# A change to a kernel

A Trainium2 kernel in raw Bass. Each change is traced through the code before it is run; then its result is given, and at the end why.

## The inputs

The reference program's inputs, by name, type and shape:

~~~text
x: float32 [6250, 128]
src: int32 [106250]
dst: int32 [106250]
edge_attr_128: float32 [106250, 128]
L0_gnn_phm_rule: float32 [4, 4, 4]
L0_gnn_W: float32 [4, 32, 32]
L0_gnn_bias: float32 [128]
L0_gnn_beta: float32 []
L1_gnn_W: float32 [128, 128]
L1_gnn_a: float32 [64]
~~~

## The kernel

This version passes the check below. Parts that the changes do not touch are left out, as marked.

~~~python
import concourse.bass as bass
from concourse import mybir
from contextlib import ExitStack
F32 = mybir.dt.float32
BF16 = mybir.dt.bfloat16
I32 = mybir.dt.int32
ALU = mybir.AluOpType
ACT = mybir.ActivationFunctionType
P = 128
def sweep(eng, count, unroll, stages, reach=2, until=None):
    def static_step(s):
        for lag, stage in stages:
            if 0 <= s - lag < count:
                stage(s - lag, (s - lag) % unroll, (s - lag) // unroll)
    turns = (count - 1) // unroll
    first = -(-(max(lag for lag, _ in stages) + reach) // unroll)
    for s in range(first * unroll):
        static_step(s)
    with eng.Fori(first, turns) as i:
        for u in range(unroll):
            for lag, stage in stages:
                stage(i * unroll + (u - lag), (u - lag) % unroll, i if u >= lag else i - 1)
    for s in range(turns * unroll, until or count + max(lag for lag, _ in stages)):
        static_step(s)
def straight(count, stages):
    for s in range(count + max(lag for lag, _ in stages)):
        for lag, stage in stages:
            if 0 <= s - lag < count:
                stage(s - lag)
def apart(eng):
    eng.nop(nofuse=True)
def later(item, n):
    return not isinstance(item, int) or item >= n
def gnn_kernel(nc, x_in, src_in, dst_in, ea_in, rule_in, w0_in, bias_in, beta_in, w1_in, a_in, out):
    N, D = x_in.shape
    E = src_in.shape[0]
    PH = rule_in.shape[0]
    DB = D // PH
    HD = a_in.shape[0] // 2
    H = D // HD
    GB = 4
    GE = GB * P
    RING = 8
    NG = -(-E // (GE * RING)) * RING
    NB = NG * GB
    CT = -(-NB // P)
    FULL = E // P
    NT = -(-N // P)
    LAST = N - (NT - 1) * P
    NBAT = -(-NT // GB)
    TW = D + 2 * H
# ... lines 52 to 55 left out
    WIN = GE
    HALF = RING // 2
    OFF = 512
    WXB = 4
# ... lines 60 to 65 stand in the diff
        def sb(name, shape, dt=F32):
            return ctx.enter_context(nc.sbuf_tensor(name, shape, dt))
        def sem(name):
            return ctx.enter_context(nc.semaphore(name))
# ... lines 70 to 77 stand in the diff
        iota_f = sb("iota_f", [P, P])
        group_pick = sb("group_pick", [P, P])
        head_mask = sb("head_mask", [P, H])
        head_spread = sb("head_spread", [H, D])
# ... lines 82 to 87 stand in the diff
        phm_neg = sb("phm_neg", [P, D])
        spare = sb("spare", [1, 1])
        rule_rep = sb("rule_rep", [P, PH, PH])
# ... lines 91 to 94 left out
        w1_aug = sb("w1_aug", [P, TW])
        a_col = sb("a_col", [P, 2])
        a_heads = sb("a_heads", [P, 2 * H])
        flag_b = sb("flag_b", [P, CT, P], BF16)
        blk_f = sb("blk_f", [P, CT, 3])
        blk_pair = sb("blk_pair", [P, 2, CT])
        blk_i = sb("blk_i", [2 * CT, P], I32)
        blk_row = sb("blk_row", [1, 2, CT * P], I32)
        packed = sb("packed", [1, CT * P // GB], I32)
# ... lines 104 to 125 stand in the diff
        acc = sb("acc", [P, 2, N + WIN])
        h_rows = acc[:, 0, 0:NBAT * GE].rearrange("p (b t d) -> p b t d", b=NBAT, d=D)
# ... lines 128 to 134 stand in the diff
        scale = sb("scale", [P, RING])
        carried = sb("carried", [P, 2])
# ... lines 137 to 143 stand in the diff
        logit_v = sb("logit_v", [P, GB * H])
        logit = sb("logit", [P, WGT, GB * H])
        logit_d = sb("logit_d", [P, 2, GB * H])
        dst_i, src_i = (over(b).bitcast(I32) for b in (pos, fin))
        down, around = over(elu_e)[:, 0, :], over(elu_e)[:, 1, :]
        dst_f, src_f, start_f = (over(b) for b in (aggT, hT, seg_max))
        sums = ctx.enter_context(nc.psum_tensor("sums", [P, 2, 2, WIN], F32))
        shift_psum = sums[:, 1, 0, :]
        wgt_psum = sums[:, 1, 1, :]
        head_wgt = sums[:, 1, 0, 0:GB * H]
        head_run = sums[0:H, 1, 1, :]
# ... lines 155 to 160 stand in the diff
        prev_psum = bank[3][:, GE - 2 * CT:GE - CT]
        LDX = 7
        const_ready = sem("const_ready")
# ... lines 164 to 167 left out
        shifts_made = sem("shifts_made")
        weights_in = sem("weights_in")
        x_loaded = sems("x_loaded", LDX)
# ... lines 171 to 177 stand in the diff
        src_out = sem("src_out")
        key_T = sem("key_T")
        key_out = sem("key_out")
# ... lines 181 to 209 left out
        mid_h = sem("mid_h")
        mid_hT_psum = sem("mid_hT_psum")
        mid_hT = sem("mid_hT")
# ... lines 213 to 219 stand in the diff
        fin_neg = sem("fin_neg")
        fin_exp = sem("fin_exp")
        fin_cut = sem("fin_cut")
        fin_above = sem("fin_above")
        fin_sum = sem("fin_sum")
        fin_out = sem("fin_out")
        out_stored = sems("out_stored", 4)
        def layer_sems(k):
# ... lines 228 to 235 stand in the diff
                headed=sem(f"headed{k}"),
                added=sem(f"added{k}"),
                scanned=sem(f"scanned{k}"),
# ... lines 239 to 242 left out
                onehots=sem(f"onehots{k}"),
                onehotsT=sem(f"onehotsT{k}"),
                spread=sem(f"spread{k}"),
                targets=sem(f"targets{k}"),
                logits=sem(f"logits{k}"),
# ... lines 248 to 253 left out
        L0, L1 = layer_sems(0), layer_sems(1)
        TABLE_BANKS = ((0, GB), (GB, CT))
        W_DMA = 3 + 2 * PH + H
        self_res = sem("self_res")
        packed_ready = sem("packed_ready")
        def sweep_edges(eng, stages, until=None):
            sweep(eng, NG, RING, stages, reach=RING, until=until)
# ... lines 261 to 297 left out
        def offsets(eng, g):
            word = eng.value_load(packed[0:1, bass.ds(g, 1)], min_val=0, max_val=(WIN - P) * (1 + OFF + OFF * OFF))
            parts = (word % OFF, word // OFF % OFF, word // (OFF * OFF))
            return [0] + [nc.s_assert_within(eng.snap(x), 0, WIN - P, skip_runtime_bounds_check_because=
                                             "9 bits each, made by a min with WIN - P") for x in parts]
        @block.sync
        def _(sp):
            step = (NT - 1) // (LDX - 1)
# ... lines 306 to 311 left out
            ct = CT - 1
# ... lines 313 to 324 left out
            def store_h(b):
                t, r = extent(b)
                wait_row_batch(sp, b)
                if t == 1:
                    sp.dma_start(h_dram[b * GE:N, :], h_rows[0:r, b, 0, :]).then_inc(h_stored, 16)
# ... lines 330 to 347 left out
            sp.dma_start(meta_g[:, 0:HALF, 0:GB], meta[:, 0:HALF, 0:GB]).then_inc(first_src, 16)
            for b in (7, 6, 9, 8, 11, 10, 12):
                store_h(b)
            def load_lists(g, s, use, k):
                half = slice(s, s + HALF)
                if later(g, RING):
                    sp.wait_ge(k["onehots"], g - (RING - HALF))
                    apart(sp)
                    if k is L0:
                        for q in range(HRING):
                            sp.wait_ge(k["gathered"][q], 64 * (2 * use - (s < HALF)))
# ... lines 359 to 363 left out
                sp.dma_start(meta_g[:, half, :], meta[:, bass.ds(g, HALF), :]).then_inc(k["listed"][s // HALF], 16)
            def load_flags(g, s, k, rows):
                if later(g, RING):
                    sp.wait_ge(k["dropped"], g - (RING - HALF))
                    apart(sp)
                run = flag_dram[bass.ds(g * GE, HALF * GE + 1)].rearrange("(a e) -> a e", a=1)
                sp.dma_start(flags[0:rows, s // HALF, :], run.to_broadcast([rows, HALF * GE + 1])
                             ).then_inc(k["flagged"][s // HALF], 16)
# ... lines 372 to 377 left out
            def load_rows(g, s, use):
                if later(g, RING):
                    sp.wait_ge(L0["multiplied"], g - (RING - 1))
                if isinstance(g, int) and (g + 1) * GE > E:
                    whole = (E - g * GE) // P
                    rest = E - g * GE - whole * P
# ... lines 384 to 387 left out
                    if rest > 0:
                        sp.dma_start(msg[0:rest, s, whole, 0:D], ea_in[E - rest:E, :]).then_inc(L0["loaded"][s], 16)
                else:
                    sp.dma_start(msg[:, s, :, 0:D],
                                 ea_in[bass.ds(g * GE, GE), :].rearrange("(b p) d -> p b d", p=P)
                                 ).then_inc(L0["loaded"][s], 16)
            def flags0(g, s, use):
                if s % HALF == 0:
# ... lines 396 to 403 stand in the diff
            sp.dma_start(flag_dram[ct * P * P:NB * P + P].rearrange("(c e) -> c e", e=P),
# ... lines 405 to 411 stand in the diff
            sp.dma_start(meta_g[:, 0:HALF, GB:2 * GB], meta[:, 0:HALF, GB:2 * GB]).then_inc(first_keys, 16)
            sp.wait_ge(flags_stored, 32)
# ... lines 414 to 419 stand in the diff
            load_lists(0, 0, 0, L1)
            def store_wx(b, u, use):
                sp.wait_ge(mid_wx, b + 1)
                if isinstance(b, int) and b == NBAT - 1:
                    sp.dma_start(wx_dram[b * GE:N, :], msg[0:LAST, u, 0, :]).then_inc(wx_stored[u], 16)
                else:
# ... lines 426 to 444 stand in the diff
            sweep_edges(sp, [(0, load1), (2, flags1)])
            def store_out(b):
                t, r = extent(b)
                sp.wait_ge(fin_out, b + 1)
                if t == 1:
                    sp.dma_start(out[b * GE:N, :], res[0:r, b % FIN, 0:D]).then_inc(out_stored[b % FIN], 16)
# ... lines 451 to 456 left out
        def loads0(g):
            if (g + 1) * GE <= E:
                return 1
            left = max(E - g * GE, 0)
            return (left >= P) + (left % P > 0)
        @block.gpsimd
        def _(pool):
            pool.memset(dst_i[:, CT - 1, :], NOWHERE).then_inc(pads_in, 1)
            pool.memset(src_i[:, CT - 1, :], 0).then_inc(pads_in, 1)
            pool.memset(over(elu_e)[:, 0:2, :], 0.0).then_inc(shifts_made, 1)
            pool.memset(ident[:, :], 0.0).then_inc(self_pool, 1)
# ... lines 468 to 472 left out
            pool.affine_select(out=ident[:, :], in_=ident[:, :], pattern=[[-1, P]], compare_op=ALU.not_equal,
                               fill=1.0, base=0, channel_multiplier=1).then_inc(self_pool, 1)
            pool.affine_select(out=group_pick[:, :].rearrange("p (g b) -> p g b", b=GB),
                               in_=group_pick[:, :].rearrange("p (g b) -> p g b", b=GB),
                               pattern=[[-GB, P // GB], [0, GB]], compare_op=ALU.not_equal,
                               fill=1.0, base=0, channel_multiplier=1).then_inc(self_pool, 1)
            pool.affine_select(out=head_pick[:, :], in_=head_pick[:, :], pattern=[[-HD, H]], compare_op=ALU.not_equal,
                               fill=1.0, base=0, channel_multiplier=1).then_inc(self_pool, 1)
            pool.affine_select(out=head_mask[:, :], in_=head_mask[:, :], pattern=[[-HD, H]], compare_op=ALU.is_ge,
                               fill=0.0, base=0, channel_multiplier=1).then_inc(self_pool, 1)
            pool.affine_select(out=head_spread[:, :], in_=head_spread[:, :], pattern=[[1, D]], compare_op=ALU.is_ge,
                               fill=0.0, base=0, channel_multiplier=-HD).then_inc(self_pool, 1)
            pool.wait_ge(shifts_made, 1)
            pool.affine_select(out=down, in_=down, pattern=[[-1, P]], compare_op=ALU.not_equal,
                               fill=1.0, base=1, channel_multiplier=1).then_inc(shifts_made, 1)
            pool.affine_select(out=around, in_=around, pattern=[[P, P]], compare_op=ALU.not_equal,
                               fill=1.0, base=1 - P, channel_multiplier=1).then_inc(shifts_made, 1)
            pool.wait_ge(self_pool, 10)
            pool.affine_select(out=head_mask[:, :], in_=head_mask[:, :], pattern=[[HD, H]], compare_op=ALU.is_ge,
                               fill=0.0, base=HD - 1, channel_multiplier=-1).then_inc(self_pool, 1)
# ... lines 493 to 504 stand in the diff
                wait_row_batch(pool, b)
                tiles = nodes[:, b * GB:(b + 1) * GB, :]
                pool.tensor_tensor(tiles, tiles, h_rows[:, b, :, :], ALU.add).then_inc(pool_sum, 1)
            pool.wait_ge(h_stored, 16 * NBAT)
            def gather0(g, s, use):
                if isinstance(g, int) and g < HALF:
                    pool.wait_ge(first_src, 16)
                    if g == 2:
                        pool.wait_ge(key_out, len(TABLE_BANKS))
                elif s < HALF:
                    pool.wait_ge(L0["listed"][0], 16 * use)
                else:
                    pool.wait_ge(L0["listed"][1], 16 * (use + 1))
                if later(g, HRING):
                    pool.wait_ge(L0["lifted"], g - (HRING - 1))
                apart(pool)
                for b in range(GB):
                    n = real_rows(g, b)
                    if n:
                        pool.indirect_dma_start(hg[0:n, s % HRING, b, :], None, h_dram,
                                                bass.IndirectOffsetOnAxis(ap=meta_g[0:n, s, b:b + 1], axis=0)
                                                ).then_inc(L0["gathered"][s % HRING], 16)
# ... lines 527 to 530 left out
            pool.wait_ge(L0["dropped"], NG)
# ... lines 532 to 534 left out
            straight(NBAT, [(0, even_bias)])
            def near0(b):
                w = LAST if b == NBAT - 1 else GE
                seed = logs(b)[:, 0:w]
                pool.wait_ge(mid_seed, b + 1)
                if b >= 2:
                    pool.wait_ge(mid_lifted, b - 1)
                pool.tensor_tensor(diff[:, b % 2, 0:w], acc[:, 1, b * GE:b * GE + w], seed, ALU.mult).then_inc(mid_near, 1)
# ... lines 543 to 548 stand in the diff
                    pool.wait_ge(L1["multiplied"], g - (RING - 1))
                apart(pool)
                for b in range(GB):
                    n = real_rows(g, b)
                    if n:
                        pool.indirect_dma_start(msg[0:n, s, b, :], None, wx_dram,
                                                bass.IndirectOffsetOnAxis(ap=meta_g[0:n, s, b:b + 1], axis=0)
                                                ).then_inc(L1["gathered"][s], 16)
            for u in range(WXB):
                pool.wait_ge(wx_stored[u], 16 * ((NBAT - 1 - u) // WXB + 1))
            sweep_edges(pool, [(0, gather1)])
            def residual_sum(b):
                t, r = extent(b)
                tiles = above[0:r, b % FIN, 0:t * D]
                if b in POOL_RELU:
# ... lines 564 to 566 left out
                    pool.tensor_scalar(tiles, ring_h[0:r, b % HRING, 0:t * D], 0.0, None, ALU.max).then_inc(fin_cut, 1)
# ... lines 568 to 574 left out
        def _(act):
            ct = CT - 1
# ... lines 577 to 579 left out
            def load_list(flat, tile, done):
                act.dma_start(tile[:, 0:ct, :], flat[0:ct * P * P].rearrange("(t c e) -> c t e", c=P, e=P)).then_inc(done, 16)
                act.dma_start(tile[0:tail, ct, :], rows(flat, ct * P * P, tail)).then_inc(done, 16)
# ... lines 583 to 589 left out
            def h_by_act(b):
                t, r = extent(b)
                for i in range(t):
                    n = b * GB + i
                    ins = act.activation(h_rows[:, b, i, :], nodes[:, n, :], ACT.Relu,
                                         bias=norm[:, 1, n:n + 1], scale=norm[:, 0, n:n + 1])
                ins.then_inc(h_act, 1)
            meta_t = meta[:, :, :].rearrange("p (t g) k -> p t g k", t=CT)
            def table(half, at):
                lo, hi = TABLE_BANKS[half]
# ... lines 600 to 603 left out
            for half, (lo, hi) in enumerate(TABLE_BANKS):
                act.wait_ge(src_T, hi)
                act.activation(meta_t[:, lo:hi, :, 0:GB], table(half, half), ACT.Copy).then_inc(src_out, 1)
# ... lines 607 to 613 left out
            def merge(g, s, use, k, read_out, where=own_sums):
                if not (isinstance(g, int) and g == 0):
                    node = act.value_load(blk_row[0:1, 1, bass.ds(g * GB, 1)], min_val=0, max_val=N - 1)
                act.wait_ge(k["summed"], g + 1)
                if isinstance(g, int) and g == 0:
                    if read_out is not None:
                        act.wait_ge(read_out, NBAT)
                    act.activation(acc[:, :, 0:WIN], where, ACT.Copy).then_inc(k["merged"], 1)
# ... lines 622 to 654 left out
            def lift0(g, s, use):
                turn = 2 * use + (s >= HRING)
                act.wait_ge(L0["gathered"][s % HRING], 64 * turn + gather_signals(g))
                if later(g, 1):
                    act.wait_ge(L0["added"], g)
                act.activation(row_psum, ring_h[:, s % HRING, :], ACT.Copy).then_inc(L0["lifted"], 1)
# ... lines 661 to 673 left out
            act.wait_ge(L0["merged"], NG)
# ... lines 675 to 681 left out
            def lift_near0(b):
                w = LAST if b == NBAT - 1 else GE
                act.wait_ge(mid_near, b + 1)
                if b >= HRING:
                    act.wait_ge(mid_agg, b - HRING + 1)
                act.activation(bank[b % HRING][:, 0:w], diff[:, b % 2, 0:w], ACT.Copy).then_inc(mid_lifted, 1)
# ... lines 688 to 706 left out
            def h1(b):
                if b >= 2:
                    act.wait_ge(mid_hT_psum, b - 1)
                for t in range(1 if b == NBAT - 1 else GB):
                    n = b * GB + t
                    ins = act.activation(hn[:, b % 2, t, :], nodes[:, n, :], ACT.Relu,
                                         bias=norm[:, 1, n:n + 1], scale=norm[:, 0, n:n + 1])
                ins.then_inc(mid_h, 1)
            straight(NBAT, [(0, h1)])
            def weigh1(g, s, use):
                act.wait_ge(L1["shifted"], g + 1)
                if later(g, 1):
                    act.wait_ge(L1["multiplied"], g)
                act.activation(head_wgt, logit_d[:, s % 2, :], ACT.Exp).then_inc(L1["headed"], 1)
                if later(g, WGT):
                    act.wait_ge(L1["summed"], g - (WGT - 1))
                act.activation(wgt[:, s % WGT, :, :].rearrange("p b (h d) -> p (b h) d", h=H),
                               logit_d[:, s % 2, :].rearrange("p (k a) -> p k a", a=1).to_broadcast([P, GB * H, HD]),
# ... lines 725 to 734 stand in the diff
            last(weigh1, 2)
            last(merge1, 4)
            last(weigh1, 1)
# ... lines 738 to 756 left out
        def _(dve):
            dve.memset(nodes[:, NT - 1, :], 0.0).then_inc(node_pad, 1)
            links = [0]
            def link(ins):
                links[0] += 1
                ins.then_inc(setup_dve, 1)
                dve.wait_ge(setup_dve, links[0])
            def statistics(b):
                apart(dve)
                for t in range(1 if isinstance(b, int) and b == NBAT - 1 else GB):
                    ins = dve.bn_stats(stats[:, bass.ds(b * GB + t, 1), :].rearrange("p a k -> p (a k)"),
                                       nodes[:, bass.ds(b * GB + t, 1), :].rearrange("p a d -> p (a d)"))
                ins.then_inc(measured, 1)
            def norm_nodes(lo, hi):
# ... lines 771 to 784 left out
                dve.scalar_tensor_tensor(norm[:, 1, lo:hi], m, -0.5, y, ALU.mult, ALU.mult).then_inc(normed, 1)
# ... lines 786 to 804 left out
            for k, b in enumerate(BY_DVE):
                line = diff[:, k % 2, :]
                for i in range(GB):
                    n = b * GB + i
                    ins = dve.tensor_scalar(line[:, i * D:(i + 1) * D], nodes[:, n, :],
                                            norm[:, 0, n:n + 1], norm[:, 1, n:n + 1], ALU.mult, ALU.add)
                ins.then_inc(h_line, 1)
# ... lines 812 to 815 left out
            dve.tensor_copy(dst_f[:, :, :], dst_i[:, :, :]).then_inc(dst_rows, 1)
# ... lines 817 to 819 left out
            link(dve.tensor_tensor(start_f[:, :, 0], dst_f[:, :, 0], prev_psum, ALU.not_equal))
            dve.tensor_scalar(flag_b[:, :, :], start_f[:, :, :], -BIG, None, ALU.mult).then_inc(flags_made, 1)
            link(dve.tensor_tensor(blk_f[:, :, 0], dst_f[:, :, 0], bank[3][:, GE - CT:GE], ALU.subtract))
            link(dve.tensor_copy(blk_f[:, :, 1], bank[3][:, GE - CT:GE]))
            link(dve.tensor_scalar(blk_pair[:, 0, :], blk_f[:, :, 0], 0.0, float(WIN - P), ALU.max, ALU.min))
# ... lines 825 to 831 stand in the diff
                t, r = extent(b)
                wait_row_batch(dve, b)
                tiles = nodes[:, b * GB:b * GB + t, :]
                dve.tensor_tensor(tiles, tiles, h_rows[:, b, 0:t, :], ALU.add).then_inc(dve_sum, 1)
            dve.wait_ge(blk_loaded, 16)
            off_b = blk_row[0:1, 0, :].rearrange("a (g b) -> a g b", b=GB)
# ... lines 838 to 840 left out
            dve.tensor_tensor(packed[:, :], part[:, :], off_b[:, :, 1], ALU.bitwise_or).then_inc(packed_ready, 1)
            dve.wait_ge(weights_in, 16 * W_DMA)
            for n in range(PH):
                left = rule_rep[:, n, :].rearrange("p (j a) -> p j a", a=1).to_broadcast([P, PH, DB])
# ... lines 845 to 850 left out
            dve.tensor_scalar(beta_ident[:, :], ident[:, :], beta[:, 0:1], None, ALU.mult).then_inc(beta_ready, 1)
            for j in range(2):
                ins = dve.tensor_scalar(a_heads[:, j * H:(j + 1) * H], head_mask[:, :], a_col[:, j:j + 1], None, ALU.mult)
            ins.then_inc(a_made, 1)
            dve.wait_ge(aug_psum, 1)
            dve.tensor_copy(w1_aug[:, 0:D], bank[0][:, 0:D])
            dve.tensor_copy(w1_aug[:, D:TW], bank[0][:, D:TW]).then_inc(aug_ready, 1)
            def one_hot(g, s, use, k):
                if later(g, RING):
                    dve.wait_ge(k["summed"], g - (RING - 1))
                dve.wait_ge(k["listed"][s // HALF], 16 * (use + 1))
                key = meta_g[:, s, GB:2 * GB].bitcast(F32)
                for b in range(GB):
                    ins = dve.tensor_scalar(onehot[:, s, b, :], iota_f[:, :], key[:, b:b + 1], None, ALU.is_equal)
                ins.then_inc(k["onehots"], 1)
            def segment_max(g, s, use, k, n, data):
                par = s % 2
                run = data if k is L0 else head_run
                run_end = seg_max[0:n, 1 - par, GE - 1:GE]
                lo = s % HALF * GE
                flag = flags[0:n, s // HALF, lo:lo + GE + 1]
                dve.wait_ge(k["flagged"][s // HALF], 16 * (use + 1))
# ... lines 873 to 885 left out
                if not (isinstance(g, int) and g == 0):
                    if later(g, RING):
                        dve.wait_ge(k["factored"], g - (RING - 1))
                    dve.scalar_tensor_tensor(drop[0:n, s:s + 1], run_end, seg_max[0:n, par, 0:1],
                                             flag[:, 0:1], ALU.subtract, ALU.add).then_inc(k["dropped"], 1)
                else:
                    dve.memset(drop[0:n, s:s + 1], 0.0).then_inc(k["dropped"], 1)
            def add0(g, s, use):
                base = sum(loads0(q) for q in range(s, min(g, NG) if isinstance(g, int) else 0, RING))
# ... lines 895 to 910 left out
            def one_hot0(g, s, use):
                if later(g, RING):
                    dve.wait_ge(L0["summed"], g - (RING - 1))
# ... lines 914 to 921 left out
                dve.tensor_tensor(onehot[:, s, :, :], steps, key, ALU.is_equal).then_inc(L0["onehots"], 1)
# ... lines 923 to 941 left out
            def quotient0(b):
# ... lines 943 to 946 left out
                dve.scalar_tensor_tensor(rows, bank[b % HRING][:, 0:w], 2.0, rows, ALU.subtract, ALU.mult).then_inc(mid_agg, 1)
# ... lines 948 to 961 left out
            def hT1(b, u, use):
                dve.wait_ge(mid_hT_psum, b + 1)
                if later(b, 2):
                    dve.wait_ge(mid_wx_psum, b - 1)
                w = P if isinstance(b, int) and b == NBAT - 1 else GE
                dve.tensor_copy(hT[:, u % 2, 0:w], bank[u % 2][:, 0:w]).then_inc(mid_hT, 1)
            def wx1(b, u, use):
# ... lines 969 to 989 stand in the diff
                                         ).then_inc(L1["logits"], 1)
            def maxima1(g, s, use):
                dve.wait_ge(L1["msgT"], g + 1)
                segment_max(g, s, use, L1, H, bank[2][0:H, :])
            def shift1(g, s, use):
                dve.wait_ge(L1["unturned"], g + 1)
                if later(g, 2):
                    dve.wait_ge(L1["weighed"], g - 1)
                dve.tensor_tensor(logit_d[:, s % 2, :], logit[:, s % WGT, :], bank[3][:, 0:GB * H], ALU.subtract
                                  ).then_inc(L1["shifted"], 1)
            def products1(g, s, use):
                if later(g, 2):
                    dve.wait_ge(L1["summed"], g - 1)
                dve.wait_ge(L1["headed"], g + 1)
                head = head_wgt.rearrange("p (b h a) -> p b h a", h=H, a=1).to_broadcast([P, GB, H, HD])
# ... lines 1005 to 1011 stand in the diff
            last(logits1, 0)
            last(products1, 2)
            last(shift1, 1)
            last(maxima1, 0)
            last(products1, 1)
            last(shift1, 0)
            last(products1, 0)
            def divide(b):
# ... lines 1020 to 1025 left out
                if b >= HRING:
                    dve.wait_ge(fin_exp, b - HRING + 1)
                    dve.wait_ge(fin_sum, b - HRING + 1)
# ... lines 1029 to 1043 left out
        def _(pe):
            pe.wait_ge(const_ready, 1)
            pe.matmul(bank[3][:, :], zero_row[0:1, 0:P], zero_row[0:1, :], start=True, stop=True)
            def turn_table(rows_f, first, done):
                for half, (lo, hi) in enumerate(TABLE_BANKS):
                    for t in range(lo, hi):
                        pe.transpose(bank[first + half][:, (t - lo) * P:(t - lo + 1) * P], rows_f[:, t, :], ident[:, :]
                                     ).then_inc(done, 1)
            pe.wait_ge(src_rows, 1)
            turn_table(src_f, 0, src_T)
            pe.wait_ge(dst_rows, 1)
            pe.wait_ge(shifts_made, 3)
# ... lines 1056 to 1062 stand in the diff
            pe.wait_ge(src_out, len(TABLE_BANKS))
            pe.wait_ge(weights_in, 16 * W_DMA)
            pe.wait_ge(a_made, 1)
            pe.transpose(bank[0][:, 0:D], w1[:, :], ident[:, :])
            pe.matmul(bank[0][:, D:TW], w1[:, :], a_heads[:, :], start=True, stop=True).then_inc(aug_psum, 1)
            pe.wait_ge(aug_ready, 1)
            pe.wait_ge(packed_ready, 1)
            for par in range(1):
                for j in range(2):
                    ins = pe.matmul(sums[:, par, j, :], zero_row[0:1, 0:P], zero_row[0:1, :], start=True, stop=True)
            def segment_sums(g, s, k, where=own_sums, free=0):
                par = s % 2
                offset = offsets(pe, g)
                pe.wait_ge(k["onehots"], g + 1)
# ... lines 1077 to 1081 left out
                for b in range(GB):
                    off = offset[b]
                    for j, (what, slot) in enumerate(((prod, par), (wgt, s % WGT))):
                        ins = pe.matmul(where[:, j, bass.ds(off, P)], what[:, slot, b, :], onehot[:, s, b, :],
                                        start=(b == 0), stop=(b == GB - 1), skip_group_check=True)
                ins.then_inc(k["summed"], 1)
            def turn0(g, s, use):
# ... lines 1089 to 1091 left out
                for b in range(GB):
                    ins = pe.matmul(bank[s % 2][:, b * P:(b + 1) * P], msg[:, s, b, 0:D], beta_ident[:, :],
                                    start=True, stop=True)
                ins.then_inc(L0["msgT"], 1)
            def unturn0(g, s, use):
# ... lines 1097 to 1101 left out
                for b in range(GB):
                    ins = pe.matmul(shift_psum[:, b * P:(b + 1) * P], seg_max[:, s % 2, b * P:(b + 1) * P], neg_ident[:, :],
                                    start=False, stop=(b == GB - 1), skip_group_check=True)
                ins.then_inc(L0["unturned"], 1)
# ... lines 1106 to 1113 left out
            pe.wait_ge(L0["onehots"], NG)
            pe.wait_ge(L0["added"], NG)
# ... lines 1116 to 1122 left out
            def layer_out(b):
# ... lines 1124 to 1128 left out
                for i in range(t):
                    part = logs(b)[:, 0:LAST] if last else logs(b)[:, i:GE:GB]
                    ins = pe.matmul(sums[0:rows, b % 2, 0, i * D:(i + 1) * D], part, phm_neg[:, :], start=True, stop=True)
                ins.then_inc(mid_out, 1)
            straight(NBAT, [(0, layer_out)])
            def turn_h(b, u, use):
# ... lines 1135 to 1137 left out
                for t in range(1 if isinstance(b, int) and b == NBAT - 1 else GB):
                    ins = pe.transpose(bank[u][:, t * P:(t + 1) * P], hn[:, u, t, :], ident[:, :])
                ins.then_inc(mid_hT_psum, 1)
            def layer_in(b, u, use):
                pe.wait_ge(mid_hT, b + 1)
                if later(b, 2):
                    pe.wait_ge(mid_wx, b - 1)
                elif isinstance(b, int) and b == 0:
                    pe.wait_ge(self_res, NBAT)
                for t in range(1 if isinstance(b, int) and b == NBAT - 1 else GB):
# ... lines 1148 to 1170 stand in the diff
                if later(g, 1):
                    pe.wait_ge(L1["scanned"], 2 * g - 1)
                for b in range(GB):
                    ins = pe.transpose(bank[2][0:H, b * P:(b + 1) * P], logit[:, s % WGT, b * H:(b + 1) * H], ident[:, :])
                ins.then_inc(L1["msgT"], 1)
            def unturn1(g, s, use):
                pe.wait_ge(L1["dropped"], g + 1)
                if later(g, 1):
                    pe.wait_ge(L1["shifted"], g)
                if later(g, 1):
                    pe.wait_ge(L1["factored"], g)
                pe.matmul(bank[3][:, 64 + s:65 + s], head_spread[:, :], drop[0:H, s:s + 1], start=True, stop=True)
                for b in range(GB):
                    ins = pe.transpose(bank[3][:, b * H:(b + 1) * H], seg_max[0:H, s % 2, b * P:(b + 1) * P], ident[0:H, 0:H])
# ... lines 1185 to 1191 stand in the diff
            last(turn1, 0)
            pe.wait_ge(L1["spread"], NG)
            pe.wait_ge(L1["logits"], 2 * NG)
            last(sums1, 3, where=spare_sums, free=1)
            last(sums1, 2, free=1)
            last(unturn1, 0)
            last(sums1, 1, where=spare_sums, free=1)
            last(sums1, 0, free=1)
            def turn_out(b):
                t, r = extent(b)
                if b >= HRING:
                    pe.wait_ge(fin_out, b - HRING + 1)
                for i in range(t):
                    pe.transpose(sums[0:r, b % 2, b // 2 % 2, i * D:(i + 1) * D], acc[:, 1, columns(b, i)], ident[:, :])
                    ins = pe.transpose(bank[b % HRING][0:r, i * D:(i + 1) * D], acc[:, 0, columns(b, i)], ident[:, :])
                ins.then_inc(fin_psum, 1)
            pe.wait_ge(L1["merged"], NG)
# ... lines 1209 to 1228 left out
~~~

## The check

Each version is built for the chip and then run in the instruction-level simulator with its race detector on. The run must end, and the outputs must be finite and agree with the reference within bounds. A version can fail by a data race, a semaphore race, a deadlock, NaN or inf, wrong values, a read of memory that it has not written, or a refusal by the build. The simulator fills memory that was never written with NaN and refuses most reads of bytes that still belong to an earlier tile.

## Change 1, to the kernel above

~~~diff
--- before.py
+++ after.py
@@ -60,6 +60,7 @@
     DVE_SLOTS = (1, 3)
     WGT = 4
     HRING = 4
+    PIECES = 3
     assert NT % GB == 1 and (NBAT - 1) % WXB == 0 and WGT == WXB and NG % RING == 0
     ctx = ExitStack()
     with ctx:
@@ -70,8 +71,9 @@
         def sems(name, n):
             return [sem(f"{name}{i}") for i in range(n)]
         h_dram = nc.dram_tensor("h_dram", [N, D], F32, kind="Internal").ap()
-        wx_dram = nc.dram_tensor("wx_dram", [N + WIN, TW], F32, kind="Internal").ap()
+        wx_dram = nc.dram_tensor("wx_dram", [N, TW], F32, kind="Internal").ap()
         flag_dram = nc.dram_tensor("flag_dram", [NB * P + P], BF16, kind="Internal").ap()
+        key_dram = nc.dram_tensor("key_dram", [NB * P], BF16, kind="Internal").ap()
         ident = sb("ident", [P, P])
         beta_ident = sb("beta_ident", [P, P])
         iota_i = sb("iota_i", [P, P], I32)
@@ -82,6 +84,8 @@
         head_pick = sb("head_pick", [P, H])
         neg_ident = sb("neg_ident", [P, P])
         junk = sb("junk", [1, 1])
+        place_i = sb("place_i", [P, 1], I32)
+        place = sb("place", [P, 1])
         zero_row = sb("zero_row", [1, WIN], BF16)
         beta = sb("beta", [P, 1])
         bias_all = sb("bias_all", [P, D])
@@ -104,22 +108,24 @@
         part = sb("part", [1, CT * P // GB], I32)
         meta = sb("meta", [P, CT * P // GB, 2 * GB], I32)
         nodes = sb("nodes", [P, NT, D])
-        hn = sb("hn", [P, 2, GB, D])
+        turn_rows = sb("turn_rows", [P, 4, GE])
+        hn = turn_rows[:, 0:2, :].rearrange("p u (t d) -> p u t d", t=GB)
         hn_row = hn[:, :, :, :].rearrange("p u t d -> p u (t d)")
-        hT = sb("hT", [P, 2, GE])
+        hT = turn_rows[:, 2:4, :]
+        key_rows = turn_rows[:, :, :].rearrange("p r e -> p (r e)").bitcast(BF16).rearrange("p (k e) -> p k e", k=2)
         stats = sb("stats", [P, NT, 6])
         mean_2 = sb("mean_2", [P, NT])
         spread_v = sb("spread_v", [P, NT])
         newton = sb("newton", [P, NT])
         norm = sb("norm", [P, 2, NT])
-        ring_h = sb("ring_h", [P, HRING, GE])
+        shared = sb("shared", [P, HRING + 6, GE])
+        ring_h = shared[:, 0:HRING, :]
         hg = ring_h[:, :, :].rearrange("p r (b d) -> p r b d", d=D)
         inv_head = sb("inv_head", [P, 2, GB * H])
         aggT = ring_h[:, 2:4, :]
+        node_logit = shared[0:PIECES * H, :, :].rearrange("p r e -> p (r e)").bitcast(BF16)[:, 0:N + WIN]
         FIN = 4
-        pos = sb("pos", [P, 2, GE])
-        elu_e = sb("elu_e", [P, 2, GE])
-        fin = sb("fin", [P, 2, GE])
+        pos, elu_e, fin = (shared[:, i:i + 2, :] for i in range(HRING, HRING + 6, 2))
         def over(buffer):
             flat = buffer[:, :, :] if len(buffer.shape) == 3 else buffer[:, :, :, :].rearrange("p a b c -> p a (b c)")
             return flat.rearrange("p a b -> p (a b)")[:, 0:CT * P].rearrange("p (t e) -> p t e", e=P)
@@ -128,7 +134,11 @@
         msg = sb("msg", [P, RING, GB, TW])
         meta_g = sb("meta_g", [P, RING, 2 * GB], I32)
         flags = sb("flags", [P, 2, HALF * GE + 1], BF16)
-        window = sb("window", [P, RING, GB, H])
+        ident_b = sb("ident_b", [P, P], BF16)
+        window = sb("window", [P, 2, GB, PIECES * H], BF16)
+        key_b = sb("key_b", [P, CT, P], BF16)
+        pieces = sb("pieces", [P, 2, GB, PIECES * H], BF16)
+        piece_rest = sb("piece_rest", [P, GB, H])
         seg_max = sb("seg_max", [P, 2, GE])
         diff = sb("diff", [P, 2, GE])
         drop = sb("drop", [P, RING])
@@ -137,7 +147,7 @@
         wgt = sb("wgt", [P, WGT, GB, D])
         prod = sb("prod", [P, 2, GB, D])
         onehot = sb("onehot", [P, RING, GB, P])
-        onehotT = sb("onehotT", [P, 2, GE])
+        onehotT = sb("onehotT", [P, 2, GE], BF16)
         log_rows = msg[:, :, :, :].rearrange("p r b t -> p (r b t)")
         res = onehot[:, 0:FIN, :, :].rearrange("p s b d -> p s (b d)")
         above = wgt[:, :, :, :].rearrange("p s b d -> p s (b d)")
@@ -155,6 +165,8 @@
         banks = ctx.enter_context(nc.psum_tensor("banks", [P, 4, GE], F32))
         bank = [banks[:, i, :] for i in range(4)]
         row_psum = bank[2]
+        window_psum = bank[0][:, 0:GB * PIECES * H]
+        target_psum = bank[1][:, 0:GB * H]
         own_sums = sums[:, 0, :, :]
         spare_sums0, spare_sums = banks[:, 2:4, :], banks[:, 0:2, :]
         iota_psum = bank[3][:, 0:P]
@@ -171,7 +183,9 @@
         node_pad = sem("node_pad")
         setup_dve = sem("setup_dve")
         base_found = sem("base_found")
-        key_rows = sem("key_rows")
+        keys_made = sem("keys_made")
+        key_flat = sem("key_flat")
+        keys_stored = sem("keys_stored")
         dst_rows = sem("dst_rows")
         src_rows = sem("src_rows")
         src_T = sem("src_T")
@@ -213,7 +227,11 @@
         mid_wx_psum = sem("mid_wx_psum")
         mid_wx = sem("mid_wx")
         wx_stored = sems("wx_stored", WXB)
-        pads_stored = sem("pads_stored")
+        pads_made = sem("pads_made")
+        piece_made = sem("piece_made")
+        pieces_made = sem("pieces_made")
+        pieces_psum = sem("pieces_psum")
+        pieces_kept = sem("pieces_kept")
         fin_psum = sem("fin_psum")
         fin_inv = sem("fin_inv")
         fin_y = sem("fin_y")
@@ -228,8 +246,9 @@
             return dict(
                 listed=sems(f"listed{k}_", 2),
                 flagged=sems(f"flagged{k}_", 2),
+                keyed=sems(f"keyed{k}_", 2 * k),
+                windowed=sem(f"windowed{k}"),
                 loaded=sems(f"loaded{k}_", (RING, 0)[k]),
-                windowed=sems(f"windowed{k}_", (0, RING)[k]),
                 gathered=sems(f"gathered{k}_", (HRING, RING)[k]),
                 msgT=sem(f"msgT{k}"),
                 lifted=sem(f"lifted{k}"),
@@ -396,8 +415,6 @@
                     load_flags(g, s, L0, P)
             sp.wait_ge(h_stored, 16 * NBAT)
             sp.wait_ge(const_ready, 1)
-            sp.dma_start(wx_dram[N:N + WIN, :].rearrange("(t p) d -> p t d", p=P), msg[:, 0, :, :]
-                         ).then_inc(pads_stored, 16)
             sp.wait_ge(flags_made, 1)
             sp.dma_start(flag_dram[0:ct * P * P].rearrange("(t c e) -> c t e", c=P, e=P), flag_b[:, 0:ct, :]
                          ).then_inc(flags_stored, 16)
@@ -405,7 +422,6 @@
                          flag_b[0:NB - ct * P + 1, ct, :]).then_inc(flags_stored, 16)
             sp.wait_ge(blk_made, 1)
             sp.dma_start(blk_row[:, :, :].rearrange("a k (t c) -> a (k t) c", c=P), blk_i[:, :]).then_inc(blk_loaded, 16)
-            sp.wait_ge(pads_stored, 16)
             for g in range(2):
                 load_rows(g, g, 0)
             sp.wait_ge(key_out, len(TABLE_BANKS))
@@ -414,6 +430,11 @@
             for g in range(2, HALF):
                 load_rows(g, g, 0)
             sweep_edges(sp, [(0, load0), (1, flags0)])
+            sp.wait_ge(key_flat, 1)
+            sp.dma_start(key_dram[0:ct * P * P].rearrange("(t c e) -> c t e", c=P, e=P), key_b[:, 0:ct, :]
+                         ).then_inc(keys_stored, 16)
+            sp.dma_start(key_dram[ct * P * P:NB * P].rearrange("(c e) -> c e", e=P), key_b[0:NB - ct * P, ct, :]
+                         ).then_inc(keys_stored, 16)
             sp.wait_ge(L0["onehots"], NG)
             for q in range(HRING):
                 sp.wait_ge(L0["gathered"][q], 64 * (NG // HRING - 1) + gather_signals(NG - HRING + q))
@@ -426,19 +447,18 @@
                     sp.dma_start(wx_dram[bass.ds(b * GE, GE), :].rearrange("(p t) d -> p (t d)", t=GB),
                                  msg[:, u, :, :].rearrange("p t d -> p (t d)")).then_inc(wx_stored[u], 16)
             sweep(sp, NBAT, WXB, [(0, store_wx)])
-            sp.wait_ge(packed_ready, 1)
+            sp.wait_ge(keys_stored, 32)
+            sp.wait_ge(mid_wx, NBAT)
             def load1(g, s, use):
-                if s % HALF == 0 and later(g, 1):
+                if s % HALF:
+                    return
+                if later(g, 1):
                     load_lists(g, s, use, L1)
-                if isinstance(g, int) and g == 0:
-                    for u in range(WXB):
-                        sp.wait_ge(wx_stored[u], 16 * ((NBAT - 1 - u) // WXB + 1))
                 if later(g, RING):
-                    sp.wait_ge(L1["targets"], g - (RING - 1))
-                first = sp.value_load(blk_row[0:1, 1, bass.ds(g * GB, 1)], min_val=0, max_val=N - 1)
-                offset = offsets(sp, g)
-                for b in range(GB):
-                    sp.dma_start(window[:, s, b, :], wx_dram[bass.ds(first + offset[b], P), D + H:TW]).then_inc(L1["windowed"][s], 16)
+                    sp.wait_ge(L1["onehotsT"], g - (RING - HALF))
+                    apart(sp)
+                run = key_dram[bass.ds(g * GE, HALF * GE)].rearrange("(a e) -> a e", a=1)
+                sp.dma_start(key_rows[:, s // HALF, :], run.to_broadcast([P, HALF * GE])).then_inc(L1["keyed"][s // HALF], 16)
             def flags1(g, s, use):
                 if s % HALF == 0:
                     load_flags(g, s, L1, H)
@@ -493,12 +513,15 @@
             pool.affine_select(out=head_spread[:, :], in_=head_spread[:, :], pattern=[[-1, D]], compare_op=ALU.is_ge,
                                fill=0.0, base=HD - 1, channel_multiplier=HD).then_inc(self_pool, 1)
             pool.iota(iota_i[:, :], pattern=[[1, P]], base=0, channel_multiplier=0).then_inc(self_pool, 1)
-            pool.wait_ge(self_pool, 13)
+            pool.iota(place_i[:, :], pattern=[[1, 1]], base=0, channel_multiplier=1).then_inc(self_pool, 1)
+            pool.wait_ge(self_pool, 14)
+            pool.tensor_copy(place[:, :], place_i[:, :]).then_inc(self_pool, 1)
+            pool.tensor_copy(ident_b[:, :], ident[:, :]).then_inc(self_pool, 1)
             pool.tensor_copy(iota_f[:, :], iota_i[:, :]).then_inc(self_pool, 1)
             pool.memset(spare[:, :], 1.0).then_inc(self_pool, 1)
             pool.memset(zero_row[:, :], 0.0).then_inc(self_pool, 1)
             pool.memset(msg[:, :, :, :], 0.0).then_inc(self_pool, 1)
-            pool.wait_ge(self_pool, 17)
+            pool.wait_ge(self_pool, 20)
             pool.memset(junk[:, :], 0.0).then_inc(const_ready, 1)
             pool.wait_ge(h_dve, len(BY_DVE))
             for b in POOL_SUMS:
@@ -543,6 +566,26 @@
                 pool.wait_ge(mid_near, b + 1)
                 pool.tensor_tensor(seed, acc[:, 0, b * GE:b * GE + w], seed, ALU.mult).then_inc(mid_quot, 1)
             straight(NBAT, [(0, near0)])
+            pool.memset(node_logit[:, N:N + WIN], 0.0).then_inc(pads_made, 1)
+            def split_logits(b, u, use):
+                t = 1 if isinstance(b, int) and b == NBAT - 1 else GB
+                logits = msg[:, u, 0:t, D + H:TW]
+                rest = piece_rest[:, 0:t, :]
+                pool.wait_ge(mid_wx, b + 1)
+                if later(b, 2):
+                    pool.wait_ge(pieces_psum, b - 1)
+                step = 2 * (PIECES - 1) * b
+                for i in range(PIECES):
+                    piece = pieces[:, u % 2, 0:t, i * H:(i + 1) * H]
+                    left = logits if i == 0 else rest
+                    ins = pool.tensor_copy(piece, left)
+                    if i < PIECES - 1:
+                        ins.then_inc(piece_made, 1)
+                        pool.wait_ge(piece_made, step + 2 * i + 1)
+                        pool.tensor_tensor(rest, left, piece, ALU.subtract).then_inc(piece_made, 1)
+                        pool.wait_ge(piece_made, step + 2 * i + 2)
+                ins.then_inc(pieces_made, 1)
+            straight(NBAT, [(0, lambda b: split_logits(b, b % WXB, b // WXB))])
             def gather1(g, s, use):
                 pool.wait_ge(L1["listed"][s // HALF], 16 * (use + 1))
                 if later(g, RING):
@@ -725,10 +768,11 @@
                                ACT.Exp).then_inc(L1["weighed"], 1)
                 act.activation(scale[:, s:s + 1], bank[3][:, 64 + s:65 + s], ACT.Exp).then_inc(L1["factored"], 1)
             def spread1(g, s, use):
-                act.wait_ge(L1["onehotsT"], g + 1)
+                act.wait_ge(L1["windowed"], g + 1)
                 if later(g, 2):
                     act.wait_ge(L1["targets"], g - 1)
-                act.activation(onehotT[:, s % 2, :], bank[0][:, :], ACT.Copy).then_inc(L1["spread"], 1)
+                act.activation(window[:, s % 2, :, :].rearrange("p b k -> p (b k)"), window_psum, ACT.Copy
+                               ).then_inc(L1["spread"], 1)
             def merge1(g, s, use, where=own_sums):
                 merge(g, s, use, L1, mid_agg, where)
             sweep_edges(act, [(5, weigh1), (1, spread1), (7, merge1)], until=NG + 2)
@@ -825,7 +869,9 @@
             link(dve.tensor_tensor(blk_pair[:, 1, :], blk_pair[:, 0, :], blk_f[:, :, 1], ALU.add))
             dve.tensor_tensor(dst_f[:, :, :], dst_f[:, :, :],
                               blk_pair[:, 1, :].rearrange("p (t a) -> p t a", a=1).to_broadcast([P, CT, P]), ALU.subtract
-                              ).then_inc(key_rows, 1)
+                              ).then_inc(keys_made, 1)
+            dve.wait_ge(keys_made, 1)
+            dve.tensor_copy(key_b[:, :, :], dst_f[:, :, :]).then_inc(key_flat, 1)
             dve.wait_ge(blk_T, 1)
             dve.tensor_copy(blk_i[:, :], sums[0:2 * CT, 1, 0, 0:P]).then_inc(blk_made, 1)
             for b in DVE_SUMS:
@@ -969,21 +1015,38 @@
                 dve.wait_ge(mid_wx_psum, b + 1)
                 if later(b, WXB):
                     dve.wait_ge(wx_stored[u], 16 * use)
+                    apart(dve)
+                    dve.wait_ge(pieces_made, b - (WXB - 1))
                 if not (isinstance(b, int) and b == NBAT - 1):
                     dve.tensor_copy(msg[:, u, IN_BANK, :], sums[:, u % 2, 1, 0:TW])
                 t = 1 if isinstance(b, int) and b == NBAT - 1 else IN_BANK
                 dve.tensor_copy(msg[:, u, 0:t, :], bank[2 + u % 2][:, 0:t * TW].rearrange("p (t d) -> p t d", d=TW)
                                 ).then_inc(mid_wx, 1)
-            sweep(dve, NBAT, WXB, [(1, hT1), (3, wx1)])
+            def keep_logits(b, u, use):
+                dve.wait_ge(pieces_psum, b + 1)
+                if isinstance(b, int) and b == NBAT - 1:
+                    dve.tensor_copy(node_logit[:, b * GE:N], sums[0:PIECES * H, u % 2, 0, 0:LAST]).then_inc(pieces_kept, 1)
+                else:
+                    dve.tensor_copy(node_logit[:, bass.ds(b * GE, GE)].rearrange("h (p t) -> h t p", t=GB),
+                                    sums[0:PIECES * H, u % 2, 0, :].rearrange("h (t p) -> h t p", t=GB)
+                                    ).then_inc(pieces_kept, 1)
+            sweep(dve, NBAT, WXB, [(1, hT1), (5, keep_logits), (3, wx1)])
             def one_hot1(g, s, use):
                 one_hot(g, s, use, L1)
+            def one_hotT1(g, s, use):
+                dve.wait_ge(L1["keyed"][s // HALF], 16 * (use + 1))
+                if later(g, 2):
+                    dve.wait_ge(L1["targets"], g - 1)
+                lo = s % HALF * GE
+                dve.tensor_scalar(onehotT[:, s % 2, :], key_rows[:, s // HALF, lo:lo + GE], place[:, 0:1], None, ALU.is_equal
+                                  ).then_inc(L1["onehotsT"], 1)
             def logits1(g, s, use):
                 dve.wait_ge(L1["gathered"][s], 64 * use + gather_signals(g))
                 dve.wait_ge(L1["targets"], g + 1)
                 if later(g, 1):
                     dve.wait_ge(L1["logits"], 2 * g)
                 dve.tensor_tensor(logit_v[:, :].rearrange("p (b h) -> p b h", h=H),
-                                  bank[1][:, 0:GB * H].rearrange("p (b h) -> p b h", h=H),
+                                  target_psum.rearrange("p (b h) -> p b h", h=H),
                                   msg[:, s, :, D:D + H], ALU.add).then_inc(L1["logits"], 1)
                 dve.wait_ge(L1["logits"], 2 * g + 1)
                 dve.scalar_tensor_tensor(logit[:, s % WGT, :], logit_v[:, :], 0.2, logit_v[:, :], ALU.mult, ALU.max
@@ -1005,7 +1068,7 @@
                 dve.tensor_tensor(prod[:, s % 2, :, :].rearrange("p b (h d) -> p b h d", h=H), head,
                                   msg[:, s, :, 0:D].rearrange("p b (h d) -> p b h d", h=H), ALU.mult
                                   ).then_inc(L1["multiplied"], 1)
-            sweep_edges(dve, [(6, products1), (3, logits1), (5, shift1), (4, maxima1), (0, one_hot1)], until=NG + 2)
+            sweep_edges(dve, [(6, products1), (3, logits1), (5, shift1), (4, maxima1), (1, one_hotT1), (0, one_hot1)], until=NG + 2)
             last(products1, 3)
             last(shift1, 2)
             last(maxima1, 1)
@@ -1056,7 +1119,7 @@
             pe.matmul(prev_psum, down, dst_f[:, :, P - 1], start=True, stop=False, skip_group_check=True)
             pe.matmul(prev_psum[:, 1:CT], around, dst_f[:, 0:CT - 1, P - 1], start=False, stop=True, skip_group_check=True)
             pe.matmul(bank[3][:, GE - CT:GE], group_pick[:, :], dst_f[:, :, 0], start=True, stop=True).then_inc(base_found, 1)
-            pe.wait_ge(key_rows, 1)
+            pe.wait_ge(keys_made, 1)
             pe.transpose(sums[0:2 * CT, 1, 0, 0:P], blk_pair[:, :, :].rearrange("p k t -> p (k t)"), ident[:, :]
                          ).then_inc(blk_T, 1)
             turn_table(dst_f, 2, key_T)
@@ -1148,23 +1211,37 @@
                     where = sums[:, u, 1, 0:TW] if t == IN_BANK else bank[2 + u][:, t * TW:(t + 1) * TW]
                     ins = pe.matmul(where, hT[:, u, t * P:(t + 1) * P], w1_aug[:, :], start=True, stop=True)
                 ins.then_inc(mid_wx_psum, 1)
-            sweep(pe, NBAT, 2, [(1, turn_h), (2, layer_in)])
+            def turn_logits(b, u, use):
+                pe.wait_ge(pieces_made, b + 1)
+                if later(b, 2):
+                    pe.wait_ge(pieces_kept, b - 1)
+                for t in range(1 if isinstance(b, int) and b == NBAT - 1 else GB):
+                    ins = pe.matmul(sums[0:PIECES * H, u, 0, t * P:(t + 1) * P], pieces[:, u, t, :], ident_b[:, :],
+                                    start=True, stop=True)
+                ins.then_inc(pieces_psum, 1)
+            sweep(pe, NBAT, 2, [(1, turn_h), (5, turn_logits), (2, layer_in)])
             pe.wait_ge(mid_wx, NBAT)
-            def onehotT1(g, s, use):
-                pe.wait_ge(L1["onehots"], g + 1)
+            pe.wait_ge(pieces_kept, NBAT)
+            pe.wait_ge(pads_made, 1)
+            def windows1(g, s, use):
+                node = pe.value_load(blk_row[0:1, 1, bass.ds(g * GB, 1)], min_val=0, max_val=N - 1)
+                offset = offsets(pe, g)
                 if later(g, 1):
                     pe.wait_ge(L1["spread"], g)
                 for b in range(GB):
-                    ins = pe.transpose(bank[0][:, b * P:(b + 1) * P], onehot[:, s, b, :], ident[:, :])
-                ins.then_inc(L1["onehotsT"], 1)
+                    ins = pe.matmul(window_psum[:, b * PIECES * H:(b + 1) * PIECES * H],
+                                    node_logit[:, bass.ds(node + offset[b], P)], ident_b[0:PIECES * H, 0:PIECES * H],
+                                    start=True, stop=True)
+                ins.then_inc(L1["windowed"], 1)
             def targets1(g, s, use):
                 pe.wait_ge(L1["spread"], g + 1)
-                pe.wait_ge(L1["windowed"][s], 16 * GB * (use + 1))
+                pe.wait_ge(L1["onehotsT"], g + 1)
                 if later(g, 1):
                     pe.wait_ge(L1["logits"], 2 * g - 1)
                 for b in range(GB):
-                    ins = pe.matmul(bank[1][:, b * H:(b + 1) * H], onehotT[:, s % 2, b * P:(b + 1) * P], window[:, s, b, :],
-                                    start=True, stop=True)
+                    for i in range(PIECES):
+                        ins = pe.matmul(target_psum[:, b * H:(b + 1) * H], onehotT[:, s % 2, b * P:(b + 1) * P],
+                                        window[:, s % 2, b, i * H:(i + 1) * H], start=(i == 0), stop=(i == PIECES - 1))
                 ins.then_inc(L1["targets"], 1)
             def turn1(g, s, use):
                 pe.wait_ge(L1["logits"], 2 * g + 2)
@@ -1185,7 +1262,7 @@
                 ins.then_inc(L1["unturned"], 1)
             def sums1(g, s, use, where=own_sums, free=0):
                 segment_sums(g, s, L1, where, free)
-            sweep_edges(pe, [(4, turn1), (1, onehotT1), (7, sums1), (2, targets1), (4, unturn1)], until=NG + 2)
+            sweep_edges(pe, [(4, turn1), (1, windows1), (7, sums1), (2, targets1), (4, unturn1)], until=NG + 2)
             last(turn1, 1)
             last(sums1, 4)
             last(unturn1, 1)
~~~

### Trace

1. Hunks in order.
   - PIECES=3 is added.
   - wx_dram loses its WIN pad rows; key_dram is new.
   - place_i and place are new.
   - hn, hT and key_rows become views of turn_rows. ring_h, pos, elu_e, fin and node_logit become views of shared.
   - ident_b, a bf16 window[2], key_b, pieces and piece_rest are new; onehotT becomes bf16.
   - window_psum is in bank 0, target_psum in bank 1.
   - Semaphores: key_rows becomes keys_made; key_flat, keys_stored, pads_made, piece_made, pieces_made, pieces_psum, pieces_kept and keyed are added, and windowed becomes a single semaphore.
   - sync: the pad store goes, the key store and key loads come in.
   - gpsimd: constants, pad memset, split_logits.
   - scalar: spread1 copies the window.
   - vector: key_b copy, keep_logits, one_hotT1.
   - tensor: turn_logits, windows1, three-piece targets1.

2. Sizes. `(NBAT - 1) % WXB == 0` and the store list reaching 12 suggest NBAT=13, NT=49, N in 6145..6272. With D=128 and H=4, TW=136. node_logit holds at most 6784 bf16, 13568 bytes, inside the 20480 bytes of shared. It covers ring_h, pos and part of elu_e row 0, on 12 partitions. key_rows: 4*512*4 bytes = 2 × 2048 bf16 = 2 × HALF*GE, exact.

3. Space. onehotT gives back 2048 bytes and window 320. key_b takes CT*256 (at most 2048), ident_b 256, pieces 192, piece_rest 64. Net growth is at most a few hundred bytes, so no sum is needed.

4. Pool constants. There are now 14 increments before `wait_ge(self_pool, 14)`, then place, ident_b, iota_f, spare, zero_row and msg: 20. The wait on 20 agrees.

5. Removed pad store. It read msg[:,0] and pads_stored held back load_rows; with the reader gone nothing needs that wait. `const_ready` is still waited, so the msg memset precedes the loads. Gathers index real nodes below N.

6. key_b's producer and the memory it reads. DVE does `dst_f ... .then_inc(keys_made, 1)`, waits keys_made 1, then runs `tensor_copy(key_b, dst_f)` with key_flat. Its read-after-write is covered. Values 0..127 are exact in bf16, and larger ones cannot round below 128.

7. Where does dst_f live? `dst_f ... = over(aggT)` and `aggT = ring_h[:, 2:4, :]`. So dst_f occupies ring slots 2 and 3. Layer 0's gather writes `hg[0:n, s % HRING, b, :]`, the same bytes, starting at g=2. Its guards are first_src, h_stored, and for g == 2 `pool.wait_ge(key_out, len(TABLE_BANKS))`. Does key_out imply that the key_b copy has finished?

8. The chain to key_out. PE waits keys_made 1, transposes blk_pair (blk_T), then `turn_table(dst_f, 2, key_T)`. Both the PE transposes and the DVE copy start from keys_made, and no printed PE line between them waits on key_flat or on a later DVE increment. The key_out increment itself is left out. src_out, its twin, is made by ACT on src_T; no printed DVE line raises key_out after the copy. On the printed lines, key_out proves that the transposes read dst_f, not that DVE did.

9. Another route through the gather's waits? h_stored comes from h_rows; DVE's share (`h_line`) precedes the key work in its program, so it proves nothing about the copy. first_src is issued by sync before. POOL_SUMS needs h_dve and row batches, again earlier products. The only printed wait on key_flat is sync's, after the whole layer 0 sweep, and it guards only key_dram. Gather(2) therefore writes ring_h[:,2] and gather(3) ring_h[:,3] with the DVE read of both slots unordered. In the old code dst_f's last DVE use was the subtraction before the key semaphore, which key_out covered.

10. split_logits. b=0: piece_made 1,2,3,4; b=1: 5..8, step 4; the waits match. The pieces slot waits pieces_psum b-1, the reader of b-2. wx1 waits pieces_made b-3, so the msg slot's reader b-4 is done. These close.

11. turn_logits and keep_logits. PE step s issues turn_logits(s-5), which needs split(s-5), which needs wx1(s-5) at DVE step s-2. DVE keep(s-5) at step s needs that PE step. wx1(b) at step b+3 needs split(b-4), then turn_logits(b-6) at PE step b-1. No cycle. For lag 5 and unroll 4, `i if u >= lag else i - 1` gives a wrong use, but keep_logits and turn_logits ignore it. Bank sums[.,u,0] is reused only after pieces_kept b-1. The order (t p) to (p t) agrees with the wx_dram row order.

12. Pad memset of node_logit[N:N+WIN]. It lands at bytes 12290 and up, in elu_e row 0, straight after near0. Whether the middle phase uses elu_e is in left-out lines. In layer 1, node + offset + P is at most N-1+384+128 = N+511, within N+512, and zeros are there under pads_made.

13. windows1. lhsT [12,128], rhs [12,12], output [128,12], all bf16 into fp32 PSUM. blk_row reaches PE through packed_ready, since DVE waited blk_loaded before making packed. Bank 0 is rewritten only after spread g. Bank 1 is rewritten after logits 2g-1, the add that read it. Each column group in targets1 opens with start and adds two more before the next start, which the Trainium skill's PSUM page allows within one bank.

14. key_rows loads. g=0 waits keys_stored 32 and mid_wx NBAT, so all hn and hT users are done. g=4 fills half 1 first. g=8 waits onehotsT 4, the readers of half 0. keyed counts 16*(use+1). The largest source end is NG*GE = NB*P. One-hot slots wait targets g-1; layer 1 shows no cycle at the lags 1, 1, 2, 3.

15. Weighing. Deadlock, shape, count and value checks close. What stays open is the new late DVE read of dst_f against the gathers into ring slots 2 and 3. The Trainium skill's overview says the engines run in parallel and synchronize only through semaphores, so DVE's short copy usually finishing first orders nothing. An unseen key_out that DVE raised, or that waited on DVE's later work, would close it; the printed lines give no such edge. The forecast is a data race on ring_h slots 2 and 3, met in layer 0's first gathers, with values likely still right. The elu_e overlap ranks second.

Verdict before the run: it fails with a data race (chance of passing: 20 in 100).

### Result

The version failed with a data race.

~~~text
RaceCondition: Single-core race (core 0)
WRITE(shared) without proper synchronization with prior op READ(shared) which is DVE instruction #112, but this WRITE is only synchronized with DVE instructions through #111. The current op is SDMA packets on SWDGE queue 0 (qPoolDynamic) engines 0,1,2,3,4,5,6,7,8,9,10,11,12,13,14,15 (#8 on engine 0).
Prior Instruction I-5094 : DVE TensorCopy wait:S[keys_made]>=1 out=[dt.bfloat16@key_b_set:[[896, 128], [1, 896]]] in=[dt.float32@shared_set+1024:[[5120, 128], [1, 896]]]  update:S[key_flat]++1
Current Instruction I-677 :  PL DMACopy out=[dt.float32@shared_set+1024:[[5120, 128], [1, 128]]] in=[dt.float32@h_dram_set:[[128, 6250], [1, 128]], dt.int32@meta_g_set+16:[[64, 128], [1, 1]], R[Pool_last_index_675]] queue=qPoolDynamic mode=Copy oob_is_err=True cce_op=AluOpType.bypass single_packet=False ant_dge_precooked=False  update:S[gathered0_2]+=16
~~~

## Trying a fix

Steps 7 to 9 found it: I-5094 is DVE's `key_b` copy reading `dst_f` at `shared_set+1024`; I-677 is the `gathered0_2` gather writing there. `key_out` does not cover #112. The gather needs `key_flat`, which that copy raises; Pool's order then covers slot 3.

~~~diff
--- before.py
+++ after.py
@@ -535,4 +535,5 @@
                     if g == 2:
                         pool.wait_ge(key_out, len(TABLE_BANKS))
+                        pool.wait_ge(key_flat, 1)
                 elif s < HALF:
                     pool.wait_ge(L0["listed"][0], 16 * use)
~~~

The wait stands before the first gather into slots 2 and 3 and names the copy's own increment, so both slots are ordered after the read. The copy waits only for `keys_made`, which needs no later gather, so no cycle appears. No space or count changes. The remaining risk is a second fault hidden until now: `node_logit` and `key_rows` lie over buffers whose middle and final users are partly left out. Chance of passing: 66 in 100.

The patched version passed the check.

The pass confirms that gathers 2 and 3 lacked only the edge from DVE's `key_b` copy; no further fault hid behind it in the check. The patched version was not run on a chip. The patch cures the fault: it names the copy's own increment and adds no wider wait. It keeps all of the change and gives up only the freedom of gather 2, and the Pool work after it, to start before that copy ends.

## Why change 1 failed

The rule is the one in the Trainium skill's overview: engines run in parallel and are ordered only by semaphores, so a write must wait for every earlier reader of its bytes on another engine, each by a chain that proves that read complete. Before the change the subtraction into `dst_f` was its last printed DVE use, and the `key_out` chain covered it.

A chip is exposed too, since an early gather would corrupt the keys in `key_b`. Neither version was run on one.

The trace in hindsight. The forecast named the right failure and the right slots. Steps 6 to 9 decided it, and they hold. Recounted: 14 and then 20 Pool increments; 2048 float32 elements per partition bitcast into 4096 bf16, two `key_rows` halves of 2048; `piece_made` 1 to 4, then 5 to 8. The message gives N = 6250 and CT = 7, within the trace's ranges. Step 8 rested on the left-out `key_out` line; the message's bound of #111 settles that it gave no edge past the copy. Steps 12 and 15 left the `elu_e` overlap open; the patched version keeps it and passes, so the check does not object. That settles nothing about a chip.

To carry over. When a change adds a later reader on another engine to a buffer that shares bytes with a ring, check that the ring's first writer waits for that reader's own semaphore, or for a later one that follows from it, and not only for one that a different reader's chain carries.
